# Regrouping the closing layer norm's variance, inverse root and shift work across the Vector and Pool engines

A Trainium2 kernel in raw Bass, reviewed for correctness before it was run.

## The reference

~~~python
import numpy as np
import jax
import jax.numpy as jnp
def _softmax(x, axis=-1):
    return jax.nn.softmax(x, axis=axis)
def _gelu(x):
    return jax.nn.gelu(x, approximate=True)
def _silu(x):
    return jax.nn.silu(x)
def _sigmoid(x):
    return jax.nn.sigmoid(x)
def _layernorm(x, axis=-1, eps=1e-05):
    m = jnp.mean(x, axis=axis, keepdims=True)
    v = jnp.var(x, axis=axis, keepdims=True)
    return (x - m) / jnp.sqrt(v + eps)
def _scatter_add(tgt, idx, src, axis=0):
    return tgt.at[idx].add(src)
def _segment_sum(src, seg, n):
    return jax.ops.segment_sum(src, seg, n)
kernel_name = 'mk_decoder_postln_d1_seqx_r4_be1f2b'
def setup_inputs(seed: int=0):
    np.random.seed(seed)
    _w = jnp.asarray
    def _rec_inputs():
        import jax
        import jax.numpy as jnp
        _rk = jax.random.key(seed)
        x = -0.0002928 + 1 * jax.random.normal(jax.random.fold_in(_rk, 1), (16, 128, 256), jnp.float32)
        _lenS = 128 - jax.random.randint(jax.random.fold_in(_rk, 7), (16,), 0, max(1, 128 // 4) + 1, jnp.int32)
        _lenS2 = 128 - jax.random.randint(jax.random.fold_in(_rk, 8), (16,), 0, max(1, 128 // 4) + 1, jnp.int32)
        _ctx_1024P = jax.random.normal(jax.random.fold_in(_rk, 11), (16, 16, 256), jnp.float32)
        _ctx_1024c = jax.random.dirichlet(jax.random.fold_in(_rk, 511), 0.3 * jnp.ones((16,), jnp.float32), (16, 128))
        _ctx_1024t = jnp.einsum('bsk,bkd->bsd', _ctx_1024c, _ctx_1024P)
        _ctx_1024t = _ctx_1024t * jax.lax.rsqrt(jnp.mean(jnp.square(_ctx_1024t)) + 1e-12) * 0.953939
        ctx_1024 = -1.39393e-06 + 0.999914 * (_ctx_1024t + 0.3 * jax.random.normal(jax.random.fold_in(_rk, 611), (16, 128, 256), jnp.float32))
        return (x, ctx_1024)
    x, ctx_1024 = _rec_inputs()
    def _L0_attn_setup():
        import jax, jax.numpy as jnp
        import numpy as np
        B, N, C, H = (4, 2048, 256, 16)
        D = C // H
        EPS = 1e-05
        key = jax.random.key(seed)
        ks = jax.random.split(key, 10)
        s = 1.0 / np.sqrt(C)
        return {'x': jax.random.normal(ks[0], (B, N, C), jnp.float32), 'Wq': jax.random.uniform(ks[1], (C, C), jnp.float32, -s, s), 'bq': jax.random.uniform(ks[2], (C,), jnp.float32, -s, s), 'Wk': jax.random.uniform(ks[3], (C, C), jnp.float32, -s, s), 'bk': jax.random.uniform(ks[4], (C,), jnp.float32, -s, s), 'Wv': jax.random.uniform(ks[5], (C, C), jnp.float32, -s, s), 'bv': jax.random.uniform(ks[6], (C,), jnp.float32, -s, s), 'Wo': jax.random.uniform(ks[7], (C, C), jnp.float32, -s, s), 'bo': jax.random.uniform(ks[8], (C,), jnp.float32, -s, s), 'ln_g': jnp.ones((C,), jnp.float32), 'ln_b': jnp.zeros((C,), jnp.float32)}
    _L0_attn_all = _L0_attn_setup()
    _L0_attn_in = {k: v for k, v in _L0_attn_all.items() if k in ('Wq', 'bq', 'Wk', 'bk', 'Wv', 'bv', 'Wo', 'bo', 'ln_g', 'ln_b')}
    del _L0_attn_all
    def _L0_xattn_setup():
        import jax, jax.numpy as jnp
        import numpy as np
        D_MODEL = 256
        N_HEADS = 16
        D_KEYS = D_MODEL // N_HEADS
        key = jax.random.key(seed)
        ks = jax.random.split(key, 11)
        B, L, S = (2, 512, 512)
        inp = {'queries': jax.random.normal(ks[0], (B, L, D_MODEL), dtype=jnp.float32), 'keys': jax.random.normal(ks[1], (B, S, D_MODEL), dtype=jnp.float32), 'values': jax.random.normal(ks[2], (B, S, D_MODEL), dtype=jnp.float32), 'Wq': jax.random.normal(ks[3], (D_MODEL, D_MODEL), dtype=jnp.float32) / np.sqrt(D_MODEL), 'bq': jax.random.normal(ks[4], (D_MODEL,), dtype=jnp.float32) / np.sqrt(D_MODEL), 'Wk': jax.random.normal(ks[5], (D_MODEL, D_MODEL), dtype=jnp.float32) / np.sqrt(D_MODEL), 'bk': jax.random.normal(ks[6], (D_MODEL,), dtype=jnp.float32) / np.sqrt(D_MODEL), 'Wv': jax.random.normal(ks[7], (D_MODEL, D_MODEL), dtype=jnp.float32) / np.sqrt(D_MODEL), 'bv': jax.random.normal(ks[8], (D_MODEL,), dtype=jnp.float32) / np.sqrt(D_MODEL), 'Wo': jax.random.normal(ks[9], (D_MODEL, D_MODEL), dtype=jnp.float32) / np.sqrt(D_MODEL), 'bo': jax.random.normal(ks[10], (D_MODEL,), dtype=jnp.float32) / np.sqrt(D_MODEL)}
        return inp
    _L0_xattn_all = _L0_xattn_setup()
    _L0_xattn_in = {k: v for k, v in _L0_xattn_all.items() if k in ('Wq', 'bq', 'Wk', 'bk', 'Wv', 'bv', 'Wo', 'bo')}
    del _L0_xattn_all
    def _L0_ffn_setup():
        import jax, jax.numpy as jnp
        import numpy as np
        B, S, D = (2, 256, 256)
        E, H, K, G = (8, 512, 2, 64)
        key = jax.random.key(seed)
        ks = jax.random.split(key, 5)
        return {'x': jax.random.normal(ks[0], (B, S, D), jnp.float32), 'wg1': jax.random.normal(ks[1], (D, G), jnp.float32) * 0.02, 'bg1': jnp.zeros((G,), jnp.float32), 'wg2': jax.random.normal(ks[2], (G, E), jnp.float32) * 0.02, 'w_in': jax.random.uniform(ks[3], (E, D, H), jnp.float32, -1.0 / D, 1.0 / D), 'w_out': jax.random.uniform(ks[4], (E, H, D), jnp.float32, -1.0 / H, 1.0 / H)}
    _L0_ffn_all = _L0_ffn_setup()
    _L0_ffn_in = {k: v for k, v in _L0_ffn_all.items() if k in ('wg1', 'bg1', 'wg2', 'w_in', 'w_out')}
    del _L0_ffn_all
    return {'x': x, 'ctx_1024': ctx_1024, 'L0_attn_Wq': _L0_attn_in['Wq'], 'L0_attn_bq': _L0_attn_in['bq'], 'L0_attn_Wk': _L0_attn_in['Wk'], 'L0_attn_bk': _L0_attn_in['bk'], 'L0_attn_Wv': _L0_attn_in['Wv'], 'L0_attn_bv': _L0_attn_in['bv'], 'L0_attn_Wo': _L0_attn_in['Wo'], 'L0_attn_bo': _L0_attn_in['bo'], 'L0_attn_ln_g': _L0_attn_in['ln_g'], 'L0_attn_ln_b': _L0_attn_in['ln_b'], 'L0_xattn_Wq': _L0_xattn_in['Wq'], 'L0_xattn_bq': _L0_xattn_in['bq'], 'L0_xattn_Wk': _L0_xattn_in['Wk'], 'L0_xattn_bk': _L0_xattn_in['bk'], 'L0_xattn_Wv': _L0_xattn_in['Wv'], 'L0_xattn_bv': _L0_xattn_in['bv'], 'L0_xattn_Wo': _L0_xattn_in['Wo'], 'L0_xattn_bo': _L0_xattn_in['bo'], 'L0_ffn_wg1': _L0_ffn_in['wg1'], 'L0_ffn_bg1': _L0_ffn_in['bg1'], 'L0_ffn_wg2': _L0_ffn_in['wg2'], 'L0_ffn_w_in': _L0_ffn_in['w_in'], 'L0_ffn_w_out': _L0_ffn_in['w_out']}
def reference(x, ctx_1024, L0_attn_Wq, L0_attn_bq, L0_attn_Wk, L0_attn_bk, L0_attn_Wv, L0_attn_bv, L0_attn_Wo, L0_attn_bo, L0_attn_ln_g, L0_attn_ln_b, L0_xattn_Wq, L0_xattn_bq, L0_xattn_Wk, L0_xattn_bk, L0_xattn_Wv, L0_xattn_bv, L0_xattn_Wo, L0_xattn_bo, L0_ffn_wg1, L0_ffn_bg1, L0_ffn_wg2, L0_ffn_w_in, L0_ffn_w_out):
    import jax
    import jax.numpy as jnp
    def _L0_attn_ref(x, Wq, bq, Wk, bk, Wv, bv, Wo, bo, ln_g, ln_b):
        import jax, jax.numpy as jnp
        import numpy as np
        B, N, C, H = (4, 2048, 256, 16)
        D = C // H
        EPS = 1e-05
        b, n, c = x.shape
        q = x @ Wq.T + bq
        k = x @ Wk.T + bk
        v = x @ Wv.T + bv
        split = lambda z: z.reshape(b, n, H, D).transpose(0, 2, 1, 3)
        q, k, v = (split(q), split(k), split(v))
        q = jax.nn.softmax(q, axis=-1)
        k = jax.nn.softmax(k, axis=-2)
        state = jnp.einsum('bhnd,bhne->bhde', k, v)
        out = jnp.einsum('bhnd,bhde->bhne', q, state)
        out = out.transpose(0, 2, 1, 3).reshape(b, n, c)
        mu = out.mean(-1, keepdims=True)
        var = out.var(-1, keepdims=True)
        out = (out - mu) * jax.lax.rsqrt(var + EPS) * ln_g + ln_b
        return out @ Wo.T + bo
    def _L0_xattn_ref(queries, keys, values, Wq, bq, Wk, bk, Wv, bv, Wo, bo):
        import jax, jax.numpy as jnp
        import numpy as np
        D_MODEL = 256
        N_HEADS = 16
        D_KEYS = D_MODEL // N_HEADS
        B, L, _ = queries.shape
        S = keys.shape[1]
        H, E = (N_HEADS, D_KEYS)
        scale = E ** (-0.5)
        q = (queries @ Wq.T + bq).reshape(B, L, H, E)
        k = (keys @ Wk.T + bk).reshape(B, S, H, E)
        v = (values @ Wv.T + bv).reshape(B, S, H, E)
        scores = jnp.einsum('blhe,bshe->bhls', q, k)
        attn = jax.nn.softmax(scores * scale, axis=-1)
        out = jnp.einsum('bhls,bshe->blhe', attn, v).reshape(B, L, H * E)
        return out @ Wo.T + bo
    def _L0_ffn_ref(x, wg1, bg1, wg2, w_in, w_out):
        import jax, jax.numpy as jnp
        import numpy as np
        B, S, D = (2, 256, 256)
        E, H, K, G = (8, 512, 2, 64)
        b, s, d = x.shape
        xt = x.reshape(-1, d)
        n = xt.shape[0]
        g = jax.nn.gelu(xt @ wg1 + bg1, approximate=False)
        logits = g @ wg2
        probs = jax.nn.softmax(logits, axis=-1)
        top_vals, top_idx = jax.lax.top_k(probs, K)
        gates = jnp.zeros_like(probs).at[jnp.arange(n)[:, None], top_idx].set(top_vals)
        h = jax.nn.gelu(jnp.einsum('nd,edh->enh', xt, w_in), approximate=False)
        o = jnp.einsum('enh,ehd->end', h, w_out)
        y = jnp.einsum('ne,end->nd', gates, o)
        return y.reshape(b, s, d)
    x = _layernorm(x + _L0_attn_ref(x, L0_attn_Wq, L0_attn_bq, L0_attn_Wk, L0_attn_bk, L0_attn_Wv, L0_attn_bv, L0_attn_Wo, L0_attn_bo, L0_attn_ln_g, L0_attn_ln_b), axis=-1)
    x = _layernorm(x + _L0_xattn_ref(x, ctx_1024, ctx_1024, L0_xattn_Wq, L0_xattn_bq, L0_xattn_Wk, L0_xattn_bk, L0_xattn_Wv, L0_xattn_bv, L0_xattn_Wo, L0_xattn_bo), axis=-1)
    x = _layernorm(x + _L0_ffn_ref(x, L0_ffn_wg1, L0_ffn_bg1, L0_ffn_wg2, L0_ffn_w_in, L0_ffn_w_out), axis=-1)
    return x
_drawn_inputs = setup_inputs
def setup_inputs(seed=0):
    import zlib
    import numpy as np
    out = dict(_drawn_inputs(seed))
    spreads = {'L0_attn_ln_g': (1.0, 0.2), 'L0_attn_ln_b': (0.0, 0.1), 'L0_ffn_bg1': (0.0, 2.0)}
    factors = {'L0_attn_bq': 8.0,
     'L0_attn_bk': 64.0,
     'L0_xattn_bq': 4.539,
     'L0_xattn_bk': 64.0,
     'L0_ffn_wg1': 26.192,
     'L0_ffn_wg2': 8.0,
     'L0_ffn_w_in': 8.0,
     'L0_ffn_w_out': 8.0}
    for name, (base, spread) in spreads.items():
        noise = np.random.default_rng([zlib.crc32(name.encode()), seed]).standard_normal(out[name].shape)
        drawn = base * np.exp(spread * noise) if base else spread * noise
        out[name] = jnp.asarray(drawn.astype(out[name].dtype))
    for name, factor in factors.items():
        out[name] = (out[name] * factor).astype(out[name].dtype)
    return out
~~~

## The kernel before

This version passed the check below.

Parts that the change does not touch are left out, as marked.

~~~python
from contextlib import ExitStack
import numpy as np
import concourse.bass as bass
from concourse import mybir
f32 = mybir.dt.float32
f16 = mybir.dt.float16
bf16 = mybir.dt.bfloat16
ACT = mybir.ActivationFunctionType
ALU = mybir.AluOpType
AX = mybir.AxisListType
NB, S, D = 16, 128, 256
NH, DH = 16, 16
NE, HID, G = 8, 512, 64
P = 128
KC = D // P
HC = HID // P
WSCALE = 256.0
PSCALE = 64.0
EPS = 1e-5
GT = 2
EARLY = 10
EDGE = (0, EARLY, 14, NB)
NG = len(EDGE) - 1
HALVES = 2
TW = HALVES * P
UNITS = (2 * NB * S + NE * (P - 1)) // P
SMALL = NE + (UNITS - NE) % 2
BIG = (UNITS - SMALL) // HALVES
MAXT = BIG + SMALL
FULL = -(-(2 * S * EARLY - NE * (TW - 1)) // TW)
MID = -(-(2 * S * NB - NE * (TW - 1)) // TW)
NX = 7
AHEAD = MAXT - BIG
CAP = NB * S + TW
RW = D + 6
RB, RG, RI = D, D + 2, D + 4
SPARE = MAXT * TW
CQV, CK, CK2, CV2, NHL = 0, 512, 768, 1024, 1280
FO, FQ2, FO2, NFL = 0, 256, 512, 768
SO, SK2, SO2 = 768, 1280, 1792
RQV, RO, RV2, RO2, NROW = 0, 512, 768, 1024, 1280
VK, VK2, VQ2, VG, VB, NVEC = 0, 2, 4, 6, 8, 10
def decoder_layer(nc, x, ctx, wpack, rows, vecs, wg1, bg1, wg2, w_in, w_out, out):
    bkt = nc.dram_tensor("bkt", (NE * CAP + TW, RW), f32).ap()
    parts = nc.dram_tensor("parts", (SPARE + 2 * NB * S, D), f32).ap()
    es = ExitStack()
    with es:
        def sb(name, shape, dt=f32):
            return es.enter_context(nc.sbuf_tensor(name, shape, dt))
        def pair(name, shape, dt=f32):
            return [sb(f"{name}{i}", shape, dt) for i in range(2)]
        def sem(name):
            return es.enter_context(nc.semaphore(name))
        ident = sb("ident", [P, P])
        identb = sb("identb", [P, P], bf16)
        blockmask = sb("blockmask", [P, P])
        mask2 = sb("mask2", [P, 2])
        bq2m = sb("bq2m", [P, 2, KC])
        pick = sb("pick", [P, 4, P], bf16)
        onesq = sb("onesq", [P, 2, 32])
        mean = sb("mean", [P, P])
        neghalf = sb("neghalf", [P, NB])
        rowb = sb("rowb", [P, NROW])
        vec = sb("vec", [P, NVEC])
        bv2 = sb("bv2", [P, KC])
        weights = sb("weights", [P, 4096])
        wh = weights[:, 0:KC * NHL // 2].bitcast(f16).rearrange("p (k n) -> p k n", k=KC)
        wl = weights[:, KC * NHL // 2:KC * NHL].bitcast(f16).rearrange("p (k n) -> p k n", k=KC)
        wf = weights[:, KC * NHL:KC * (NHL + NFL)].rearrange("p (k n) -> p k n", k=KC)
        scratch = sb("scratch", [P, 4096])
        stage = scratch[:, 0:KC * NHL].rearrange("p (k n) -> p k n", k=KC)
        XC = pair("XC", [P, 2 * KC, P])
        XCTh = pair("XCTh", [P, 2 * KC, P], f16)
        XCTl = pair("XCTl", [P, 2 * KC, P], f16)
        XB = pair("XB", [P, D])
        QV = pair("QV", [P, 2 * D])
        qmax = pair("qmax", [P, NH])
        QS = pair("QS", [P, D])
        QE = pair("QE", [P, D])
# ... lines 80 to 83 left out
        KE = pair("KE", [P, KC, P])
        ksum = pair("ksum", [P, KC])
        krec = pair("krec", [P, KC])
        QKT = pair("QKT", [P, 2 * KC, P])
        ST = pair("ST", [P, KC, P])
        OT = pair("OT", [P, KC, P])
# ... lines 90 to 93 left out
        R = pair("R", [P, 2, D])
# ... lines 95 to 99 left out
        QM = pair("QM", [P, KC, 2, P])
        QMb = [t[:].bitcast(bf16)[:, :, :, 1:2 * P:2] for t in QM]
        K2b = [t[:].bitcast(bf16)[:, :, 1:2 * P:2] for t in K2]
        NM = pair("NM", [P, 4, 32], bf16)
        MT = pair("MT", [P, P], bf16)
        EW = sb("EW", [P, NE, 2, 2048], f16)
        LS = pair("LS", [P, KC, P])
        RS = pair("RS", [P, KC, P])
        NT = pair("NT", [P, 2, KC, P])
        O2T = [t[:, 0, :, :] for t in NT]
        REC = sb("REC", [P, NB, RW])
        X2T = pair("X2T", [P, KC, P])
        rows_all = sb("rows_all", [P, NB, D])
        EX = [rows_all[:, 8 * p:8 * p + 8, :].rearrange("q b d -> q (b d)")
              .rearrange("q (u j t) -> q u j t", u=4, j=4) for p in range(2)]
        TX = [rows_all[:].rearrange("p b d -> p (b d)")[:, HALVES * RW * k:HALVES * RW * (k + 1)]
              .rearrange("p (f w) -> p f w", f=HALVES) for k in range(NX)]
        XR = [scratch[:, EARLY * P + D * k:EARLY * P + D * (k + 1)] for k in range(3)] + [sb("XR3", [P, D])[:]]
# ... lines 118 to 122 left out
        GG = scratch[:, 0:EARLY // 2 * P].rearrange("g (m t) -> g m t", t=P)
        L = sb("L", [P, NB, NE])
        LE = sb("LE", [P, NB, NE])
# ... lines 126 to 130 left out
        LG = sb("LG", [P, EARLY, NE])
        PLC = sb("PLC", [P, EARLY + 1, NE])
# ... lines 133 to 164 left out
        spot = HALVES * RW * NX
        free = rows_all[:].rearrange("p b d -> p (b d)")[:, spot:]
        passed = free[:, 0:MAXT * (NE + 1)].rearrange("p (t e) -> p t e", e=NE + 1)
        gate = free[:, 216:216 + 4 * MAXT].rearrange("p (t v f) -> p t v f", v=2, f=HALVES)
# ... lines 169 to 178 left out
        PT = [EW[:, 2 * k:2 * k + 2, :, :].rearrange("q e l n -> q (e l n)").bitcast(f32)
              .rearrange("q (b d) -> q b d", b=NB) for k in range(2)]
        EWF = [scratch[:, 2048 + 1024 * p:3072 + 1024 * p] for p in range(2)]
        TXh = [t[:].bitcast(f16).rearrange("p (c t) -> p c t", c=KC) for t in (QS[0], QS[1])]
        TXl = [t[:].bitcast(f16).rearrange("p (c t) -> p c t", c=KC) for t in (XB[0], XB[1])]
        HF = [scratch[:, 1024 * k:1024 * k + 1024].rearrange("p (h t) -> p h t", h=HC) for k in range(2)]
        HH = [t[:].bitcast(f16).rearrange("p (h t) -> p h t", h=HC) for t in QV]
        HL = [t[:].rearrange("p k d -> p (k d)").bitcast(f16).rearrange("p (h t) -> p h t", h=HC) for t in R]
        Y = [t[:].rearrange("p c t -> p (c t)").rearrange("p (f d) -> p f d", f=HALVES) for t in QKT]
        fst = sb("fst", [P, NB, 6])
        fmv = sb("fmv", [P, NB, 2])
        fnm = sb("fnm", [P, NB])
        fve = sb("fve", [P, NB])
        frs = sb("frs", [P, NB])
        bank = [es.enter_context(nc.psum_tensor(f"bank{i}", [P, 512], f32)) for i in range(8)]
        def chunks(t, n, w=P):
# ... lines 195 to 205 left out
        s_cld = [sem(f"s_cld{p}") for p in range(2)]
        s_xcT, s_xcTh, s_xcTl, s_xb = sem("s_xcT"), sem("s_xcTh"), sem("s_xcTl"), sem("s_xb")
        s_qv_ps, s_k_ps, s_qv_sb, s_qmax = sem("s_qv_ps"), sem("s_k_ps"), sem("s_qv_sb"), sem("s_qmax")
        s_qs, s_qe, s_qsum, s_qrec, s_qn = sem("s_qs"), sem("s_qe"), sem("s_qsum"), sem("s_qrec"), sem("s_qn")
        s_km, s_knb, s_ke, s_krec = sem("s_km"), sem("s_knb"), sem("s_ke"), sem("s_krec")
        s_qk_ps, s_qkT, s_st_ps, s_st = sem("s_qk_ps"), sem("s_qkT"), sem("s_st_ps"), sem("s_st")
        s_o_ps, s_oT, s_ao_ps = sem("s_o_ps"), sem("s_oT"), sem("s_ao_ps")
        s_bs = [sem(f"s_bs{n}") for n in range(3)]
        s_mv = [sem(f"s_mv{n}") for n in range(3)]
        s_ve = [sem(f"s_ve{n}") for n in range(3)]
        s_rs = [sem(f"s_rs{n}") for n in range(3)]
        s_r1, s_x1, s_x1b, s_x1T, s_x1sb = sem("s_r1"), sem("s_x1"), sem("s_x1b"), sem("s_x1T"), sem("s_x1sb")
        s_kv_ps, s_k2, s_v2 = sem("s_kv_ps"), sem("s_k2"), sem("s_v2")
        s_q2_ps, s_qm0, s_qm1 = sem("s_q2_ps"), sem("s_qm0"), sem("s_qm1")
        s_nat, s_mx, s_mT_ps, s_mT = sem("s_nat"), sem("s_mx"), sem("s_mT_ps"), sem("s_mT")
        s_sc, s_ex, s_pv = sem("s_sc"), sem("s_ex"), sem("s_pv")
        s_ln, s_rec, s_nt, s_two, s_o2T = sem("s_ln"), sem("s_rec"), sem("s_nt"), sem("s_two"), sem("s_o2T")
        s_ao2, s_r2, s_x2, s_x2T, s_x2sb = sem("s_ao2"), sem("s_r2"), sem("s_x2"), sem("s_x2T"), sem("s_x2sb")
        s_gg, s_l_ps = sem("s_gg"), sem("s_l_ps")
        s_gh, s_gcp = sem("s_gh"), sem("s_gcp")
        s_ewld = [sem(f"s_ewld{q}") for q in range(2)]
        s_sel, s_cnt_ps, s_spare = sem("s_sel"), sem("s_cnt_ps"), sem("s_spare")
        s_lcp, s_pcp = sem("s_lcp"), sem("s_pcp")
        s_off, s_gap, s_le, s_second = sem("s_off"), sem("s_gap"), sem("s_le"), sem("s_second")
        s_rec_ok, s_dest, s_home = sem("s_rec_ok"), sem("s_dest"), sem("s_home")
        s_scat = [sem(f"s_scat{g}") for g in range(NG)]
        s_pad, s_padded = sem("s_pad"), sem("s_padded")
        s_tld = [sem(f"s_tld{k}") for k in range(NX)]
        s_tT, s_tTh, s_tTl = sem("s_tT"), sem("s_tTh"), sem("s_tTl")
        s_y, s_tables = sem("s_y"), sem("s_tables")
        s_yld = [sem(f"s_yld{g}") for g in range(NB // GT)]
        s_blank = sem("s_blank")
        s_ewh, s_ewl, s_up, s_hf = sem("s_ewh"), sem("s_ewl"), sem("s_up"), sem("s_hf")
        s_hh, s_hl, s_dn = sem("s_hh"), sem("s_hl"), sem("s_dn")
        s_put = [[sem(f"s_put{k}{f}") for f in range(HALVES)] for k in range(2)]
        s_fst, s_fve, s_frs = sem("s_fst"), sem("s_fve"), sem("s_frs")
        s_fy, s_outs = sem("s_fy"), sem("s_outs")
        s_fadd, s_fnm = sem("s_fadd"), sem("s_fnm")
        B_XC, B_QV, B_KK, B_QK, B_ST, B_O, B_S0, B_AO, B_X1, B_KV = 4, 0, 7, 0, 1, 3, 4, 6, 3, 2
        B_Q2, B_Q2B, B_MT, B_PV, B_AO2, B_X2, B_GH, B_BO2, B_FOLD = 5, 0, 5, 7, 1, 0, 6, 5, 6
        NAT_BANK, SC_BANK = (0, 7, 6, 5), (2, 1, 4, 3)
        LGP = [bank[(7, 5, 5)[g]][:, 0:(EDGE[g + 1] - EDGE[g]) * NE] for g in range(NG)]
        PLP = [bank[(6, 4, 4)[g]][:, 256:256 + (EDGE[g + 1] - EDGE[g] + 1) * NE] for g in range(NG)]
        def group(b):
            return sum(b >= e for e in EDGE[1:NG])
        def halves(t):
            return HALVES if t < BIG else 1
        def upto(t):
            return HALVES * min(t, BIG) + max(t - BIG, 0)
        def put_of(r, f):
            return len(range(r, MAXT if f == 0 else BIG, 2))
        def past(row, back):
            return not isinstance(row, int) or row >= back
        def split3(pe, dst, a_h, a_l, b_h, b_l, n=KC):
            for c in range(n):
                for i, (a, b) in enumerate(((a_h, b_h), (a_h, b_l), (a_l, b_h))):
                    last = pe.matmul(dst, a(c), b(c), start=(c == 0 and i == 0), stop=(c == n - 1 and i == 2))
            return last
        def one(word, emit):
            step, b = word.split(":")
            emit(step, int(b), int(b) % 2, int(b) // 2)
        def pipeline(head, order, emit, tail):
            steps = [(word[:-2], int(word[-1])) for word in order.split()]
            for word in head.split():
                one(word, emit)
            for i in range(3, NB - 1):
                for step, lag in steps:
                    if 0 <= i - lag < NB + (step in ("weights", "ewh", "ewl")):
                        emit(step, i - lag, (i - lag) % 2, (i - lag) // 2)
            for word in tail.split():
                one(word, emit)
        block = es.enter_context(nc.Block())
        @block.sync
        def _(sp):
            sp.dma_start(vec[:], vecs).then_inc(s_vec_ld, 16)
# ... lines 281 to 301 left out
            blanks = blank[:].unsqueeze(1).to_broadcast([P, HALVES, RW])
            sp.dma_start(rows_of(slice(NE * CAP, NE * CAP + TW)), blanks).then_inc(s_spare, 16)
            def emit(step, b, p, half):
                if step == "load" and past(b, 2):
# ... lines 306 to 347 left out
            for f in range(HALVES):
                for r in range(2):
                    sp.wait_ge(s_put[r][f], 16 * put_of(r, f))
            for g in range(NB // GT):
                sp.dma_start(PT[0][:, GT * g:GT * g + GT, :],
                             parts[SPARE:SPARE + NB * S].rearrange("(s b) d -> s b d", b=NB)[:, GT * g:GT * g + GT, :])\
                  .then_inc(s_yld[g], 16)
            for g in range(NB // GT):
                sp.wait_ge(s_fy, GT * (g + 1))
                sp.dma_start(out.rearrange("b p d -> (b p) d").rearrange("(s b) d -> s b d", b=NB)[:, GT * g:GT * g + GT, :],
                             rows_all[:, GT * g:GT * g + GT, :]).then_inc(s_outs, 16)
            sp.wait_ge(s_outs, 16 * (NB // GT))
        @block.gpsimd
        def _(pool):
# ... lines 362 to 364 left out
            pool.memset(pick[:], 0.0).then_inc(s_cst, 1)
            pool.memset(neghalf[:], -0.5).then_inc(s_cst, 1)
            pool.memset(mean[:], 1.0 / D).then_inc(s_cst, 1)
            pool.memset(onesq[:], 0.0).then_inc(s_cst, 1)
# ... lines 369 to 404 left out
            def power(n, p, b):
                pool.wait_ge(s_ve[n], b + 1)
                pool.tensor_tensor(rstd[n][p][:], veps[n][p][:], neghalf[:, 0:1], ALU.pow).then_inc(s_rs[n], 1)
            def norm(n, p, b, src, dst, signal):
                power(n, p, b)
# ... lines 410 to 412 left out
            def scatter(n):
# ... lines 414 to 416 left out
                pool.nop(nofuse=True)
                pool.indirect_dma_start(bkt, bass.IndirectOffsetOnAxis(ap=dest[:, k, b:b + 1], axis=0), REC[:, b, :], None)\
                    .then_inc(s_scat[group(b)], 16)
            def emit(step, b, p, half):
# ... lines 421 to 463 left out
                    pool.wait_ge(s_two, b + 1)
                    pool.tensor_tensor(O2T[p], O2T[p], NT[p][:, 1, :, :], ALU.mult).then_inc(s_o2T, 1)
                if step in ("pw1", "pw2"):
                    power(int(step[-1]), p, b)
                if step == "n2":
                    norm(2, p, b, R2[p], REC[:, b, 0:D], s_x2)
                if step == "sc":
                    scatter(b)
                if step == "past_ex":
                    pool.wait_ge(s_ex, 4 * b + 4)
                if step == "past_sc":
                    pool.wait_ge(s_sc, 4 * b + 4)
                if step == "past_nat":
                    pool.wait_ge(s_nat, 4 * b + 4)
                if step == "past_pv":
                    pool.wait_ge(s_pv, 4 * b + 4)
                if step == "past_mT":
                    pool.wait_ge(s_mT, b + 1)
            pipeline("qs:0 xb:0 qn:0 qs:1 xb:1 qn:1 pw0:0 n1:0 qs:2 xb:2 x1b:0",
                     "pw0/2 qn/1 n1/2 xb/0 x1b/2 n2/5 nr/4 qs/0", emit,
                     "pw0:13 qn:14 n1:13 xb:15 x1b:13 n2:10 nr:11 qs:15 "
                     "pw0:14 qn:15 n1:14 x1b:14 n2:11 nr:12 pw0:15 "
                     "pw1:15 sc:0 sc:1 x1b:15 sc:2 sc:3 past_mT:14 pw2:12 sc:4 sc:5 past_sc:14 sc:6 sc:7 past_nat:15 sc:8 pw2:13 sc:9 past_ex:14 sc:10 "
                     "sc:11 past_mT:15 sc:12 sc:13 past_sc:15 sc:14 sc:15 pw2:14 sc:16 sc:17 past_pv:15 sc:18 pw2:15 sc:19 "
                     "sc:20 sc:21 sc:22 sc:23 sc:24 sc:25 sc:26 sc:27 sc:28 sc:29 sc:30 sc:31")
            def put(t):
                pool.wait_ge(s_home, t + 1)
                for f in range(halves(t)):
                    pool.wait_ge(s_y, upto(t) + f + 1)
                    pool.nop(nofuse=True)
                    pool.indirect_dma_start(parts, bass.IndirectOffsetOnAxis(ap=home[:, t, f:f + 1], axis=0),
                                            Y[t % 2][:, f, :], None).then_inc(s_put[t % 2][f], 16)
            for t in range(MAXT):
                put(t)
            def sum_of_choices(g):
                rows = slice(GT * g, GT * g + GT)
                pool.wait_ge(s_yld[g], 32)
                pool.tensor_tensor(rows_all[:, rows, :], PT[0][:, rows, :], PT[1][:, rows, :], ALU.add).then_inc(s_fadd, 1)
            for g in range(NB // GT):
                rows = slice(GT * g, GT * g + GT)
                if g % 2 == 0:
                    sum_of_choices(g + 1)
                pool.wait_ge(s_fve, g + 1)
                pool.tensor_tensor(frs[:, rows], fve[:, rows], neghalf[:, 0:GT], ALU.pow).then_inc(s_frs, 1)
        @block.scalar
        def _(act):
            act.preload_act_table_set("natural_log_exp_and_others")
            def weights_high(q):
                cols = (slice(0, 512), slice(512, 768), slice(768, 1280))[q]
                act.wait_ge(s_w_ld[q], 16)
                act.activation(wh[:, :, cols], stage[:, :, cols], ACT.Copy, scale=PSCALE).then_inc(s_wsp_h, 1)
            weights_high(0)
            def gate_hidden(lo, hi):
                at = lo % EARLY // 2
                pairs = GG[:, at:at + (hi - lo) // 2, :]
                act.wait_ge(s_gcp, hi // 2)
                act.wait_ge(s_g_ld, 80)
                act.activation(pairs, pairs, ACT.Gelu,
                               bias=bg1_c[:], scale=2.0).then_inc(s_gg, 1)
            def copy(dst, src, signal, scale=1.0):
                act.activation(dst, src, ACT.Copy, scale=scale).then_inc(signal, 1)
            def tile_high(t):
                act.wait_ge(s_tT, t + 1)
                if t >= 2:
                    act.wait_ge(s_up, t - 1)
                n = halves(t) * P
                copy(TXh[t % 2][:, :, 0:n], chunks(bank[7 - t % 2], KC, n), s_tTh)
            def emit(step, b, p, half):
                if step == "XCTh":
                    act.wait_ge(s_xcT, b + 1)
                    if past(b, 2):
                        act.wait_ge(s_qv_ps, b - 1)
                        act.wait_ge(s_k_ps, b - 1)
                        act.wait_ge(s_kv_ps, b - 1)
                    copy(XCTh[p][:], chunks(bank[B_XC], 2 * KC), s_xcTh)
                if step == "wh":
                    weights_high(b)
                if step == "gw":
                    act.wait_ge(s_vec_ld, 16)
                    act.wait_ge(s_bo_ps, 1)
                    for c in range(KC):
# ... lines 545 to 619 left out
                if step == "exps":
                    act.wait_ge(s_off, b + 1)
                    rows = slice(EDGE[b], EDGE[b + 1])
                    act.activation(LE[:, rows, :], L[:, rows, :], ACT.Exp).then_inc(s_le, 1)
                if step == "second":
                    act.wait_ge(s_gap, b + 1)
                    rows = slice(EDGE[b], EDGE[b + 1])
                    act.activation(second[:, rows], gap[:, rows], ACT.Exp).then_inc(s_second, 1)
                if step == "lcp":
# ... lines 629 to 651 left out
                          "gcp/6 OT/1 qe/0 ke/0 QM0/2", emit,
                     "ex0:11 ex1:11 ex2:11 ex3:11 XCTh:15 qkT:14 X2T:9 K2:13 X1T:13 MTc:12 V2:13 lns:11 rec:11 ewh:14 gcp:9 OT:14 "
                     "qe:15 ke:15 QM0:13 gelu:0 back:0 lcp:0 "
                     "ex0:12 ex1:12 ex2:12 ex3:12 exps:0 qkT:15 X2T:10 K2:14 X1T:14 MTc:13 V2:14 second:0 lns:12 rec:12 OT:15 "
                     "pcp:0 QM0:14 ewh:15 "
                     "ex0:13 ex1:13 ex2:13 ex3:13 K2:15 X2T:11 lns:13 rec:13 gcp:11 X1T:15 MTc:14 V2:15 ewh:16 QM0:15 "
                     "ex0:14 ex1:14 ex2:14 ex3:14 MTc:15 lns:14 rec:14 ex0:15 X2T:12 ex1:15 ex2:15 ex3:15 "
                     "X2T:13 lns:15 rec:15 gcp:13 gelu:1 X2T:14 exps:1 X2T:15 second:1 gcp:15 gelu:2 high:0 "
                     "exps:2 second:2 high:1")
            act.preload_act_table(ACT.Gelu)
            def hidden(t):
                act.wait_ge(s_up, t + 1)
                if t >= 2:
                    act.wait_ge(s_hl, upto(t - 1))
                    act.wait_ge(s_dn, t - 1)
                n = halves(t)
                hc = HC // n
                for g in range(n):
                    for dst, signal in ((HF, s_hf), (HH, s_hh)):
                        act.activation(dst[t % 2][:, hc * g:hc * g + hc, 0:n * P], chunks(bank[2 * (t % 2) + g], hc, n * P),
                                       ACT.Gelu, scale=2.0 / WSCALE).then_inc(signal, 1)
            hidden(0)
            for t in range(MAXT):
                if t == FULL - 1:
                    tile_high(FULL)
                if t + 2 < MAXT and t + 2 != FULL:
                    tile_high(t + 2)
                if t + 1 < MAXT:
                    hidden(t + 1)
            for f in range(HALVES):
                for r in range(2):
                    act.wait_ge(s_put[r][f], 16 * put_of(r, f))
            for g in range(NB // GT):
                act.dma_start(PT[1][:, GT * g:GT * g + GT, :],
                              parts[SPARE + NB * S:SPARE + 2 * NB * S].rearrange("(s b) d -> s b d", b=NB)[:, GT * g:GT * g + GT, :])\
                   .then_inc(s_yld[g], 16)
            for b in range(NB):
                if b % GT == 0:
                    act.wait_ge(s_fnm, b // GT + 1)
                act.activation(rows_all[:, b, :], rows_all[:, b, :], ACT.Identity, scale=frs[:, b:b + 1],
                               bias=fnm[:, b:b + 1]).then_inc(s_fy, 1)
        @block.vector
        def _(dve):
            chain = [0]
            def small(op):
                chain[0] += 1
                op.then_inc(s_prep, 1)
                dve.wait_ge(s_prep, chain[0])
            def weights_low(q):
                dve.wait_ge(s_wsp_h, q + 1)
                cols = (slice(0, 512), slice(512, 768), slice(768, 1280))[q]
                for c in range(KC):
                    dve.scalar_tensor_tensor(wl[:, c, cols], stage[:, c, cols], PSCALE, wh[:, c, cols],
                                             ALU.mult, ALU.subtract).then_inc(s_wsp_l, 1)
            weights_low(0)
            def bo_fold():
                dve.wait_ge(s_bo_ld, 16)
                dve.wait_ge(s_bo_ps, 1)
                dve.tensor_tensor(rowb[:, RO:RO + D], bank[B_AO][:, 0:D], rowb[:, RO:RO + D], ALU.add)\
                   .then_inc(s_bo_fold, 1)
            def wo_middle():
                dve.wait_ge(s_mean_ps, 1)
                for c in range(KC):
                    dve.tensor_tensor(wf[:, c, FO:FO + D], wf[:, c, FO:FO + D], bank[B_AO][:, D:2 * D], ALU.subtract)\
                       .then_inc(s_wo_mid, 1)
            def masks():
                dve.wait_ge(s_cstb, 6)
                small(dve.tensor_reduce(mask2[:], blockmask[:, 0:P:DH].rearrange("p (a q) -> p q a", q=2), AX.X, ALU.add))
                for q in range(2):
                    small(dve.tensor_scalar(bq2m[:, q, :], vec[:, VQ2:VQ2 + KC], mask2[:, q:q + 1], None, ALU.mult))
            def constants():
                dve.wait_ge(s_cstb, 12)
                small(dve.tensor_copy(along[:], along_i[:]))
                small(dve.tensor_scalar(steps[:], along[:], float(TW), None, ALU.mult))
                small(dve.tensor_scalar(ecap[:], along[:, 0:NE], float(CAP), None, ALU.mult))
                small(dve.tensor_scalar(down8[:], along[:, 0:NE], -1.0, float(NE), ALU.mult, ALU.add))
                small(dve.tensor_copy(spare_f[:], spare_i[:]))
                small(dve.tensor_copy(REC[:, :, RI:RI + 2], ids_i[:]))
            def stats(n, p, b, src):
# ... lines 731 to 737 left out
                grow = (1.0, 1.0, 4.0)[n]
                dve.tensor_scalar(veps[n][p][:], mv[n][p][:, 1:2], grow, grow * EPS, ALU.mult, ALU.add).then_inc(s_ve[n], 1)
            groups = [slice(EDGE[g], EDGE[g + 1]) for g in range(NG)]
            def wide(t):
                return t.unsqueeze(2).to_broadcast([P, t.shape[1], NE])
# ... lines 743 to 765 left out
            def first_gate(g):
# ... lines 767 to 769 left out
                small(dve.reciprocal(lrec[:, rows], lsum[:, rows]))
                small(dve.tensor_scalar(REC[:, rows, RG], lrec[:, rows], 1.0 / WSCALE, None, ALU.mult))
            def second_gate(g):
                rows = groups[g]
# ... lines 774 to 796 left out
            def starts(first):
                small(dve.tensor_tensor(ahead[:], lower[:], ntile[:].unsqueeze(1).to_broadcast([P, NE, NE]), ALU.mult))
                small(dve.tensor_reduce(start[:], ahead[:], AX.X, ALU.add))
                if first:
                    small(dve.tensor_scalar(start[:], start[:], float(first), None, ALU.add))
            def tables_experts(lo, hi, n, hit):
                small(dve.tensor_tensor(end[:], start[:], ntile[:], ALU.add))
# ... lines 804 to 806 left out
                small(dve.tensor_scalar(down_f[:, lo:hi], texp_f[:, lo:hi], -1.0, float(NE), ALU.mult, ALU.add))
                small(dve.tensor_scalar(texp[:, lo:hi], texp_f[:, lo:hi], float(NE - 1), None, ALU.min))
            def tables(lo, hi, part=None):
                n = hi - lo
                hit = passed[:, lo:hi, :] if lo else passed0[:]
# ... lines 812 to 824 left out
                small(dve.scalar_tensor_tensor(base_f[:, lo:hi], along[:, lo:hi], float(rows), base_f[:, lo:hi],
                                               ALU.mult, ALU.add))
                dve.tensor_scalar(base[:, lo:hi], base_f[:, lo:hi], float(NE * CAP), None, ALU.min).then_inc(s_tables, 1)
            def full_tiles(part):
                if part == 0:
# ... lines 830 to 835 left out
                small(dve.tensor_scalar(room[:], start[:], -1.0, float(FULL), ALU.mult, ALU.add))
                small(dve.tensor_scalar(room[:], room[:], 0.0, None, ALU.max))
                small(dve.tensor_tensor(used[:], room[:], ntile[:], ALU.min))
            def whole_tiles(part):
# ... lines 840 to 847 left out
            def big_tiles(part):
                if part == 0:
                    small(dve.tensor_scalar(room[:], start[:], -1.0, float(MID), ALU.mult, ALU.add))
                    small(dve.tensor_scalar(room[:], room[:], 0.0, None, ALU.max))
                    small(dve.tensor_tensor(room[:], room[:], ntile[:], ALU.min))
                    small(dve.tensor_tensor(used[:], used[:], room[:], ALU.add))
                    over_steps(total[:], 0, ALU.is_gt)
                if part == 1:
                    small(dve.tensor_copy(odd[:], ntile[:]))
                    small(dve.tensor_scalar(total[:], total[:], float(P), None, ALU.subtract))
                    over_steps(total[:], 0, ALU.is_gt)
                    small(dve.tensor_tensor(odd[:], odd[:], ntile[:], ALU.add))
                    small(dve.tensor_tensor(ntile[:], ntile[:], used[:], ALU.subtract))
                if part == 2:
                    starts(MID)
                    small(dve.tensor_scalar(start[:], start[:], float(BIG), None, ALU.min))
                    small(dve.tensor_scalar(room[:], start[:], -1.0, float(BIG), ALU.mult, ALU.add))
                    small(dve.tensor_tensor(ntile[:], ntile[:], room[:], ALU.min))
# ... lines 866 to 891 left out
            def whose(t):
                n = halves(t)
                rows = TX[t % NX][:, 0:n, :]
                small(dve.tensor_scalar(mine[:, 0:n, :], rows[:, :, RB:RB + 2], down_f[:, t:t + 1], None, ALU.is_equal))
                small(dve.tensor_tensor(picked[:, :, 0:n, :], rows[:, :, RG:RG + 4].rearrange("p f (v k) -> p v f k", v=2),
                                        mine[:, 0:n, :].unsqueeze(1).to_broadcast([P, 2, n, 2]), ALU.mult))
# ... lines 898 to 1054 left out
            def hidden_low(t):
                n = halves(t)
                hc = HC // n
                for g in range(n):
                    part = slice(hc * g, hc * g + hc)
                    dve.wait_ge(s_hf, upto(t) + g + 1)
                    dve.wait_ge(s_hh, upto(t) + g + 1)
                    if t >= 2:
                        dve.wait_ge(s_dn, t - 1)
                    dve.tensor_tensor(HL[t % 2][:, part, 0:n * P], HF[t % 2][:, part, 0:n * P], HH[t % 2][:, part, 0:n * P],
                                      ALU.subtract).then_inc(s_hl, 1)
            def gated(t):
                dve.wait_ge(s_dn, t + 1)
                for f in range(halves(t)):
                    if t >= 2:
                        dve.wait_ge(s_put[t % 2][f], 16 * (t // 2))
                    dve.scalar_tensor_tensor(Y[t % 2][:, f, :], bank[4 + t % 2][:, f * D:(f + 1) * D],
                                             gate[:, t, 0, f:f + 1], TX[t % NX][:, f, 0:D],
                                             ALU.mult, ALU.add).then_inc(s_y, 1)
            hidden_low(0)
            whole_tiles(0)
            for t in range(MAXT):
                if t == FULL - 1:
                    tile_low(FULL)
                    whose(FULL)
                    gated(t)
                    tile_low(FULL + 1)
                    whose(FULL + 1)
                    hidden_low(FULL)
                    tables_of_round(t)
                    continue
                if t + 2 < MAXT and t + 2 != FULL:
                    tile_low(t + 2)
                if t == 0:
                    whole_tiles(1)
                if t + 1 < MAXT:
                    hidden_low(t + 1)
                if t == 0:
                    whole_tiles(2)
                if t + 2 < MAXT and t + 2 != FULL:
                    whose(t + 2)
                gated(t)
                tables_of_round(t)
            def shift_rows(g):
                rows = slice(GT * g, GT * g + GT)
                dve.wait_ge(s_frs, g + 1)
                dve.scalar_tensor_tensor(fnm[:, rows], fmv[:, rows, 0], -1.0, frs[:, rows], ALU.mult, ALU.mult)\
                   .then_inc(s_fnm, 1)
            for g in range(NB // GT):
                rows = slice(GT * g, GT * g + GT)
                if g % 2 == 0:
                    dve.wait_ge(s_yld[g], 32)
                    small(dve.tensor_tensor(rows_all[:, rows, :], PT[0][:, rows, :], PT[1][:, rows, :], ALU.add))
                else:
                    dve.wait_ge(s_fadd, g // 2 + 1)
                for b in range(GT * g, GT * g + GT):
                    dve.bn_stats(fst[:, b, :], rows_all[:, b, :]).then_inc(s_fst, 1)
                for b in range(GT * g, GT * g + GT):
                    dve.wait_ge(s_fst, 2 * GT * g + b % GT + 1)
                    dve.bn_aggr(fmv[:, b, :], fst[:, b, :]).then_inc(s_fst, 1)
                dve.wait_ge(s_fst, 2 * GT * (g + 1))
                dve.tensor_scalar(fve[:, rows], fmv[:, rows, 1], EPS, None, ALU.add).then_inc(s_fve, 1)
                if g >= 1:
                    shift_rows(g - 1)
            shift_rows(NB // GT - 1)
        @block.tensor
        def _(pe):
            def w(t, col, width):
                return lambda c: t[:, c, col:col + width]
            def feature_major(dst, col, th, tl):
                for f in range(KC):
                    last = split3(pe, dst[:, f * P:(f + 1) * P],
                                  w(wh, col + f * P, P), w(wl, col + f * P, P),
                                  lambda c: th[:, c, :], lambda c: tl[:, c, :])
                return last
            def token_major(dst, col, width, th, tl):
                return split3(pe, dst, lambda c: th[:, c, :], lambda c: tl[:, c, :],
                              w(wh, col, width), w(wl, col, width))
            def full(dst, a, b):
                for c in range(KC):
                    last = pe.matmul(dst, a(c), b(c), start=(c == 0), stop=(c == KC - 1))
                return last
            def turn(dst, src, n):
                for c in range(n):
                    last = pe.transpose(dst[:, c * P:(c + 1) * P], src(c), ident[:])
                return last
            def through(signal, each, part, at):
                if isinstance(at, int):
                    at = min(at, NB - 1)
                    if at < 0:
                        return
                pe.wait_ge(signal, each * at + part)
            def gated_through(at):
                pairs = (min(at, NB - 1) + 1) // 2
                if pairs >= 1:
                    pe.wait_ge(s_gcp, pairs)
            def gate_logits(lo, hi, signal):
                g = group(lo)
                at = EDGE[g]
                ps = LGP[g]
                for b in range(lo, hi, 2):
                    last = pe.matmul(ps[:, (b - at) * NE:(b - at + 2) * NE], GG[:, b % EARLY // 2, :], wg2_f[:],
# ... lines 1157 to 1175 left out
            def rows32(u):
                return slice(32 * u, 32 * u + 32)
            def tile_turn(t):
                pe.wait_ge(s_tld[t % NX], 16 * (t // NX + 1))
# ... lines 1180 to 1207 left out
            def down(t, e):
                loaded = None
                n = halves(t)
                pe.wait_ge(s_hl, upto(t + 1))
# ... lines 1212 to 1501 left out
def kernel(**inputs):
# ... lines 1503 to 1526 left out
    args = [nc.dram_tensor(k, v.shape, mybir.dt.from_np(v.dtype), kind="ExternalInput").ap()
            for k, v in arrays.items()]
    out = nc.dram_tensor("out", (NB, S, D), f32, kind="ExternalOutput").ap()
# ... lines 1530 to 1533 left out
~~~

## The change

The last layer norm runs over 16 row blocks, which arrive in eight pairs. The change moves the addition of epsilon from the Vector engine to Pool, next to the power that follows it. It handles rows in five spans given by `LAST_EDGE` instead of eight pairs, so there are fewer small instructions and handoffs. A new semaphore, `s_fsum`, marks each Vector sum and also holds back Pool's sum of the neighbouring pair.

~~~diff
--- before.py
+++ after.py
@@ -30,8 +30,9 @@
 FULL = -(-(2 * S * EARLY - NE * (TW - 1)) // TW)
 MID = -(-(2 * S * NB - NE * (TW - 1)) // TW)
 NX = 7
 AHEAD = MAXT - BIG
+LAST_EDGE = (0, 2, 6, 10, 14, NB)
 CAP = NB * S + TW
 RW = D + 6
 RB, RG, RI = D, D + 2, D + 4
 SPARE = MAXT * TW
@@ -239,9 +240,9 @@
         s_hh, s_hl, s_dn = sem("s_hh"), sem("s_hl"), sem("s_dn")
         s_put = [[sem(f"s_put{k}{f}") for f in range(HALVES)] for k in range(2)]
         s_fst, s_fve, s_frs = sem("s_fst"), sem("s_fve"), sem("s_frs")
         s_fy, s_outs = sem("s_fy"), sem("s_outs")
-        s_fadd, s_fnm = sem("s_fadd"), sem("s_fnm")
+        s_fadd, s_fnm, s_fsum = sem("s_fadd"), sem("s_fnm"), sem("s_fsum")
         B_XC, B_QV, B_KK, B_QK, B_ST, B_O, B_S0, B_AO, B_X1, B_KV = 4, 0, 7, 0, 1, 3, 4, 6, 3, 2
         B_Q2, B_Q2B, B_MT, B_PV, B_AO2, B_X2, B_GH, B_BO2, B_FOLD = 5, 0, 5, 7, 1, 0, 6, 5, 6
         NAT_BANK, SC_BANK = (0, 7, 6, 5), (2, 1, 4, 3)
         LGP = [bank[(7, 5, 5)[g]][:, 0:(EDGE[g + 1] - EDGE[g]) * NE] for g in range(NG)]
@@ -497,15 +498,20 @@
                 put(t)
             def sum_of_choices(g):
                 rows = slice(GT * g, GT * g + GT)
                 pool.wait_ge(s_yld[g], 32)
+                pool.wait_ge(s_fsum, g // 2 + 1)
                 pool.tensor_tensor(rows_all[:, rows, :], PT[0][:, rows, :], PT[1][:, rows, :], ALU.add).then_inc(s_fadd, 1)
-            for g in range(NB // GT):
-                rows = slice(GT * g, GT * g + GT)
-                if g % 2 == 0:
-                    sum_of_choices(g + 1)
-                pool.wait_ge(s_fve, g + 1)
-                pool.tensor_tensor(frs[:, rows], fve[:, rows], neghalf[:, 0:GT], ALU.pow).then_inc(s_frs, 1)
+            def deviation(k):
+                rows = slice(LAST_EDGE[k], LAST_EDGE[k + 1])
+                pool.wait_ge(s_fst, 2 * LAST_EDGE[k + 1])
+                pool.tensor_scalar(fve[:, rows], fmv[:, rows, 1], EPS, None, ALU.add).then_inc(s_fve, 1)
+                pool.wait_ge(s_fve, k + 1)
+                pool.tensor_tensor(frs[:, rows], fve[:, rows], neghalf[:, 0:rows.stop - rows.start], ALU.pow).then_inc(s_frs, 1)
+            for k in range(NB // GT // 2):
+                sum_of_choices(2 * k + 1)
+                deviation(k)
+            deviation(NB // GT // 2)
         @block.scalar
         def _(act):
             act.preload_act_table_set("natural_log_exp_and_others")
             def weights_high(q):
@@ -685,10 +691,10 @@
                 act.dma_start(PT[1][:, GT * g:GT * g + GT, :],
                               parts[SPARE + NB * S:SPARE + 2 * NB * S].rearrange("(s b) d -> s b d", b=NB)[:, GT * g:GT * g + GT, :])\
                    .then_inc(s_yld[g], 16)
             for b in range(NB):
-                if b % GT == 0:
-                    act.wait_ge(s_fnm, b // GT + 1)
+                if b in LAST_EDGE:
+                    act.wait_ge(s_fnm, LAST_EDGE.index(b) + 1)
                 act.activation(rows_all[:, b, :], rows_all[:, b, :], ACT.Identity, scale=frs[:, b:b + 1],
                                bias=fnm[:, b:b + 1]).then_inc(s_fy, 1)
         @block.vector
         def _(dve):
@@ -1094,30 +1100,29 @@
                 if t + 2 < MAXT and t + 2 != FULL:
                     whose(t + 2)
                 gated(t)
                 tables_of_round(t)
-            def shift_rows(g):
-                rows = slice(GT * g, GT * g + GT)
-                dve.wait_ge(s_frs, g + 1)
+            def shift_rows(k):
+                rows = slice(LAST_EDGE[k], LAST_EDGE[k + 1])
+                dve.wait_ge(s_frs, k + 1)
                 dve.scalar_tensor_tensor(fnm[:, rows], fmv[:, rows, 0], -1.0, frs[:, rows], ALU.mult, ALU.mult)\
                    .then_inc(s_fnm, 1)
             for g in range(NB // GT):
                 rows = slice(GT * g, GT * g + GT)
                 if g % 2 == 0:
                     dve.wait_ge(s_yld[g], 32)
-                    small(dve.tensor_tensor(rows_all[:, rows, :], PT[0][:, rows, :], PT[1][:, rows, :], ALU.add))
+                    dve.tensor_tensor(rows_all[:, rows, :], PT[0][:, rows, :], PT[1][:, rows, :], ALU.add).then_inc(s_fsum, 1)
+                    dve.wait_ge(s_fsum, g // 2 + 1)
                 else:
                     dve.wait_ge(s_fadd, g // 2 + 1)
                 for b in range(GT * g, GT * g + GT):
                     dve.bn_stats(fst[:, b, :], rows_all[:, b, :]).then_inc(s_fst, 1)
                 for b in range(GT * g, GT * g + GT):
                     dve.wait_ge(s_fst, 2 * GT * g + b % GT + 1)
                     dve.bn_aggr(fmv[:, b, :], fst[:, b, :]).then_inc(s_fst, 1)
-                dve.wait_ge(s_fst, 2 * GT * (g + 1))
-                dve.tensor_scalar(fve[:, rows], fmv[:, rows, 1], EPS, None, ALU.add).then_inc(s_fve, 1)
-                if g >= 1:
-                    shift_rows(g - 1)
-            shift_rows(NB // GT - 1)
+                if g % 2:
+                    shift_rows(g // 2)
+            shift_rows(len(LAST_EDGE) - 2)
         @block.tensor
         def _(pe):
             def w(t, col, width):
                 return lambda c: t[:, c, col:col + width]
~~~

## The check

The check is the build for the chip, then a run in the instruction-level simulator with its race detector on. The run must end, and the outputs must be finite and agree with the reference within bounds. The ways it can end:

A. it passes
B. a data race: two accesses to the same memory (SBUF, PSUM or DRAM) that nothing orders, a PSUM bank conflict among them
C. a semaphore race: a wait that different increments can meet, or an increment or clear that is not ordered with a wait and can change what the wait sees
D. deadlock or hang: instructions wait on each other for ever, whether the build finds the cycle, the simulator stops, or the run times out
E. NaN or inf turns up in an output or on the way
F. wrong values: finite, but they differ from the reference by more than the check allows
G. a read of memory that was never written or still holds another tile's data, or an access out of bounds
H. the build refuses the kernel: no space, an operand or instruction that the hardware rules do not allow, or a check of the builder such as low-precision accumulation
I. the chip stops the program with an error

## The review, before the run

The change touches only the tail after the expert outputs are gathered. With `NB = 16` and `GT = 2` there are eight pairs. `LAST_EDGE = (0, 2, 6, 10, 14, 16)` gives five spans, k = 0..4.

**Deadlock between Vector and Pool (the riskiest point).**
- Each pair g adds four increments to `s_fst`, two from `bn_stats` and two from `bn_aggr`, so the count after pair g is 4(g+1).
- `deviation(k)` waits for `2 * LAST_EDGE[k + 1]`, which is 4, 12, 20, 28, 32. Those are the counts after pairs 0, 2, 4, 6 and 7.
- Pool's order is sum(1), dev(0), sum(3), dev(1), sum(5), dev(2), sum(7), dev(3), dev(4).
- Vector reaches `shift_rows(k)` at the end of pair 2k+1 and needs `s_frs >= k + 1`. For k < 4, `deviation(k)` needs only pair 2k, already issued, and sum(2k+1).
- sum(2k+1) needs `s_fsum >= k + 1`, which Vector posts at the start of pair 2k. That pair follows `shift_rows(k-1)`, which needs only dev(k-1), earlier in Pool's order. No cycle exists.
- The final `shift_rows(len(LAST_EDGE) - 2)` is `shift_rows(4)`. It waits for five `s_frs` increments, and `deviation(4)` supplies the fifth after `s_fst` reaches 32.

**Other semaphore counts.**
- `s_fsum` receives four increments, at g = 0, 2, 4, 6. Both engines wait for 1..4 through `g // 2 + 1`.
- `s_fadd` receives four increments, and the odd pairs wait for 1..4.
- `s_fve` and `s_frs` each receive five increments from Pool.
- `s_fnm` receives five from Vector. ACT waits for 1..5 at b = 0, 2, 6, 10, 14, and b = 16 is never reached.
- Each of these has a single producing engine. The sum no longer passes through `small`, so `chain[0]` does not advance and later `s_prep` counts are not skewed.

**Data ordering after `dve.wait_ge(s_fst, 2 * GT * (g + 1))` was removed.**
- `fmv`: Vector writes it and Pool reads column 1 behind the `s_fst` wait. Vector then reads column 0 in `shift_rows(k)` behind `s_frs`. Pool posts that only after its own `s_fst` wait covered the span, so the same-engine read-after-write is ordered through Pool.
- `fst`: each `bn_aggr` still waits for its `bn_stats` by `2 * GT * g + b % GT + 1`. Every b has its own slot, so nothing is reused.
- `fve`: Pool writes it and reads it back behind `pool.wait_ge(s_fve, k + 1)`. The Trainium skill's GPSIMD Engine Reference says consecutive Pool instructions are no barrier between cores, so this wait is the right form.
- `frs`: ACT reads it as `scale`. The order is Pool, `s_frs`, Vector, `s_fnm`, ACT.
- `rows_all`, even pairs: the Vector sum is followed by its own `s_fsum` wait before `bn_stats`.
- `rows_all`, odd pairs: the Pool sum is followed by `s_fadd`.
- ACT's in-place write to `rows_all` follows the `bn_stats` reads of the same rows, through `s_fst`, `s_frs` and `s_fnm`.

**Reuse of `rows_all` over `TX`, `gate` and `passed`.** The first sums still wait for `s_yld[g] >= 32`. Those loads are issued only after every `s_put`, and each put follows `s_y` from `gated`. Pool's new `s_fsum` wait only adds ordering.

**Output.** Sync still waits for `s_fy >= GT * (g + 1)`, and ACT still increments `s_fy` once per row block.

**Shapes and legality.** The widest span is four columns. `neghalf` is `[P, NB]` and filled by one memset, so `neghalf[:, 0:4]` is valid. The operands of `pool.tensor_scalar` are all in SBUF, and its arguments match the previous Vector call. No allocation changes. One semaphore is added: about 128 are visible before the change and eleven lines are hidden there, against the 256 on the core, of which some are reserved.

**Numerics.** The same fp32 variance plus `EPS` feeds the same power.

The place deserving least trust is `shift_rows(k)`, which reads `fmv` with no direct `s_fst` wait. The transitive path through `s_frs` covers exactly its rows, so the doubt closes.

A 95%, B 2%, C 0.7%, D 0.8%, E 0.2%, F 0.5%, G 0.2%, H 0.5%, I 0.1%.

Forecast: A.

## The result

The version passed the check. It also gave the right result on a Trainium2 chip.

## Which parts matter

Each of these was run through the same check:

- the change without its part at lines 501 to 507 (from `pool.tensor_tensor(rows_all[:, rows, :], PT[0][:, rows, :], PT[1][:, r`) of the kernel before: deadlocked ("DeadlockException: Deadlock detected! / simulate(): machine quiescent with 40 timeline(s) still parked — deadlock: /   core 0 I-13568: parked on DeviceAcquire { device: Engine { engine: Pool, component: WAIT_STAGE }, role: OTHER, parts: DeviceParts { mask: 65535, mode: 0 } }")
- the change without its part at lines 1107 to 1119 (from `small(dve.tensor_tensor(rows_all[:, rows, :], PT[0][:, rows, :], PT[1]`) of the kernel before: was refused by the build ("IndexError: tuple index out of range /   line 1536, in kernel: decoder_layer(nc, *args, out) /   line 699, in decoder_layer: @block.vector")

## Why

The change moves one handoff between Vector and Pool, and it holds because both sides count in the same units.

**Pool's `s_fst` wait.** `pool.wait_ge(s_fst, 2 * LAST_EDGE[k + 1])` asks for 4, 12, 20, 28 and 32. Vector adds four per pair, two from `bn_stats` and two from `bn_aggr`, so these are the counts after pairs 0, 2, 4, 6 and 7. The spans end at rows 2, 6, 10, 14 and 16, which are those same pairs. Pool therefore reads `fmv` only for rows already aggregated.

**Code order of the waits.** Vector's waiter `shift_rows(k)`, for k = 0..3, stands at the end of pair 2k+1. What it waits for is posted by `deviation(k)`. That stands in Pool's order after `sum_of_choices(2 * k + 1)` and needs Vector only up to pair 2k. Pool's sum needs `s_fsum` at k+1, posted at the start of pair 2k. Everything Pool needs from Vector for that post thus stands before Vector's waiter. The last call, `shift_rows(4)`, follows all eight pairs.

A first span that reached into pair 2 would break this (not run). With a six-entry `LAST_EDGE` starting (0, 6, ...), `deviation(0)` would wait for 12. Pair 2's increments would stand behind `shift_rows(0)` at the end of pair 1, and the two engines would block each other.

**The removed Vector wait.** `dve.wait_ge(s_fst, 2 * GT * (g + 1))` is gone, yet `shift_rows` still reads `fmv`. The order now runs from `bn_aggr` through `s_fst` to Pool and back through `dve.wait_ge(s_frs, k + 1)`, for exactly the same rows.

**ACT's waits.** `s_fnm` now gets five increments, and ACT waits for 1 to 5 at b = 0, 2, 6, 10 and 14. Had the old test `b % GT == 0` stayed, ACT would have asked for 6 at b = 10 and never got it (not run).

**What the partial runs decide.** Without the part at lines 501 to 507, the old Pool loop meets the new Vector loop and the run deadlocks. By the code, Pool does its sum for pair 1 and then stands at `pool.wait_ge(s_fve, g + 1)` with g = 0. The only poster of `s_fve` was Vector's `tensor_scalar`, which the change removed. Vector passes pairs 0 and 1 and then waits in `shift_rows(0)` for `s_frs`, which Pool would post only after that wait. Pool's wait has no poster at all, and Vector hangs behind it. The tool names Pool's `WAIT_STAGE` but does not print the semaphore.

Without the part at lines 1107 to 1119, the old Vector loop would call the new `shift_rows(g - 1)` up to 6, then 7. At g = 6 the call is `shift_rows(5)`, which reads `LAST_EDGE[6]` of a six-entry tuple. The build stops with the `IndexError`, a Python error rather than a hardware rule.

**Not settled.** The runs show that the Pool and Vector halves must change together. They do not isolate `pool.wait_ge(s_fsum, g // 2 + 1)`. The two sums write different rows, and the earlier version passed without it, so no data hazard in the printed code calls for it. No run tests dropping `pool.wait_ge(s_fve, k + 1)` either, and no timing is shown.

## On a chip

The version gave the right result on a Trainium2 chip, so the main question a simulator pass leaves open was answered by that run. A correct result does not prove that every engine timing is covered; that confidence rests on the waits in the code, such as `s_fsum` between Vector's sum and `bn_stats`. That wait matters because the Trainium skill's page "VectorE: DVE Perf Modes" says the pipeline drain alone does not protect a same-engine read-after-write.

## The review in hindsight

The forecast of A was right. The deciding step was listing Pool's order, "sum(1), dev(0), sum(3), dev(1)", beside Vector's. The review matched each `2 * LAST_EDGE[k + 1]` to the pair that reaches it, and showed that `shift_rows(k)` does not stand before anything Pool needs from Vector in order to post the `s_frs` it waits for. It also followed `fmv` through `s_frs` after the direct wait was removed.

One argument is loose. The review justifies `pool.wait_ge(s_fve, k + 1)` by the rule that Pool instructions are no barrier between cores. That rule concerns a core reading partitions that a different core wrote. Here `fve` is written and read elementwise over the same partitions, so each core reads its own. The quoted rule therefore does not show that the wait is needed, and no run shows that it could be dropped.

The review called `s_fsum` on Pool only added ordering, which agrees with the disjoint rows; no run isolates it.

## What to carry to other kernels

When work moves from one engine to another, check that each semaphore still has a poster. Here the old Pool loop, waiting on `s_fve` after Vector stopped posting it, deadlocked. When a loop's grouping changes, recompute every index and wait target that used the old grouping: calling the five-span `shift_rows` with pair numbers ran off `LAST_EDGE` at build time. Then write each engine's waits and posts in code order with real counts, and check that what a waiter needs never stands behind a wait that depends on it.
